# A change to a kernel

A Trainium2 kernel in raw Bass. Each change is traced through the code before it is run; then its result is given, and at the end why.

## The inputs

From the reference program:

~~~python
kernel_name = 'mk_recurrent_d1_jaxref_r2_96d178'
~~~

The reference program's inputs, by name, type and shape:

~~~text
L0_attn_x: float32 [8, 1024, 512]
L0_attn_local_qkv_w: float32 [512, 384]
L0_attn_sparse_qkv_w: float32 [512, 384]
L0_attn_memory_bank: float32 [64, 128]
L0_attn_memory_proj_w: float32 [512, 128]
L0_attn_mem_out_w: float32 [256, 128]
L0_attn_mem_out_b: float32 [128]
L0_attn_pred_in_w: float32 [512, 128]
L0_attn_pred_in_b: float32 [128]
L0_attn_pred1_w: float32 [128, 256]
L0_attn_pred1_b: float32 [256]
L0_attn_pred2_w: float32 [256, 128]
L0_attn_pred2_b: float32 [128]
L0_attn_warboss_w: float32 [512, 512]
L0_attn_warboss_b: float32 [512]
L0_ffn_w1: float32 [512, 2048]
L0_ffn_b1: float32 [2048]
L0_ffn_w2: float32 [2048, 512]
L0_ffn_b2: float32 [512]
~~~

## The kernel

This version passes the check below. Parts that the changes do not touch are left out, as marked.

~~~python
from contextlib import ExitStack
from dataclasses import dataclass
import concourse.bass as bass
from concourse import mybir
F32 = mybir.dt.float32
F32R = mybir.dt.float32r
I32 = mybir.dt.int32
ALU = mybir.AluOpType
ACT = mybir.ActivationFunctionType
AX_X = mybir.AxisListType.X
P = 128
B, S, D = 8, 1024, 512
HD, MEM = 128, 64
WIDTH = 2048
KT = D // P
HALF = 512
TILES = S // P
HTILES = HALF // P
CH = WIDTH // P
TOPK = max(1, int(S * 0.1))
ROUNDS = (TOPK + 7) // 8
ROUNDS_S = (TOPK // 2 + 7) // 8
STEPS = 2 + (2 * ROUNDS - 1) + (2 * ROUNDS_S - 1) + 2
SCALE = HD ** -0.5
EPS = 1e-5
LOWEST, HIGHEST = -3.0e38, 3.0e38
RSQRT_SEED = float(0x5F3759DF)
NEWTON = 3
WARM = 48
MP, PI, QL, QS, KL, KS, VL, VS = range(8)
JOBS = ["mp", "pi", "ql", "ms", "p1a", "p1b", "qs", "kl", "wt", "ks", "p2",
        "tr0", "tr1", "tr2", "tr3", "mo", "v01", "v23"]
FIRST_JOBS = ["mp", "pi", "ql", "ms", "p1a", "p1b", "qs", "kl", "ks", "v01", "wt", "tr0", "p2", "tr1", "mo", "tr2",
              "tr3", "v23"]
BANKS = 6
HALVES = 2 * B
LAST = HALVES - 1
U_KS, U_KL, U_VL, U_VS = 0, 2, 4, 6
T_QL, T_QS, T_MEM, T_PRED = range(4)
def jobs(n):
    return FIRST_JOBS if n == 0 else JOBS
ORDER = [(n, name) for n in range(HALVES) for name in jobs(n) if n < LAST or name[:2] != "tr"]
PLACE = {job: KT + i for i, job in enumerate(ORDER)}
OF_PLACE = {p: job for job, p in PLACE.items()}
def product(nc, out, w_hi, w_lo, x_hi, x_lo, first, last):
    nc.tensor.matmul(out, w_hi, x_hi, start=first, stop=False)
    nc.tensor.matmul(out, w_hi, x_lo, start=False, stop=False)
    return nc.tensor.matmul(out, w_lo, x_hi, start=False, stop=last)
def build(nc, x, w, out):
    xnT_d = nc.dram_tensor("xnT_scratch", [2 * B, P, KT, 2, HALF], F32)
    kv_d = nc.dram_tensor("kv_scratch", [B, P, 8, 2, HALF], F32)
    tile_d = nc.dram_tensor("tile_scratch", [B * TILES, P, 2, 4, P], F32)
    ffn_d = nc.dram_tensor("ffn_scratch", [CH, P, 2, 2, D], F32)
    with ExitStack() as outer:
        def sb(name, shape, dt):
            return outer.enter_context(nc.sbuf_tensor(name, shape, dt))
        def sem(name):
            return outer.enter_context(nc.semaphore(name))
        ident = sb("ident", [P, P], F32)
        ww_hi = sb("ww_hi", [P, KT, D], F32R)
        with nc.sbuf_tensor("ww_raw", [P, KT, D], F32) as ww_raw:
# ... lines 62 to 68 left out
        with nc.sbuf_tensor("ffn", [P, 2, 2, D], F32R) as ffn:
            pass
        shared = Shared(
# ... lines 72 to 74 left out
            scores=outer.enter_context(nc.psum_tensor("scores", [P, S], F32)),
# ... lines 76 to 81 left out
        first = stage1(nc, outer, x, w, xnT_d, kv_d, tile_d, ffn_d, shared)
# ... lines 83 to 85 left out
            def _(sp):
                first.sync(sp)
                second.sync(sp)
            @block.gpsimd
            def _(pool):
                first.gpsimd(pool)
                second.gpsimd(pool)
            @block.scalar
            def _(act):
                first.scalar(act)
                second.scalar(act)
            @block.vector
            def _(dve):
                first.vector(dve)
                second.vector(dve)
            @block.tensor
            def _(pe):
                first.tensor(pe)
                second.tensor(pe)
# ... lines 105 to 112 left out
class Shared:
# ... lines 114 to 134 left out
    kv_st: object
    tiles_st: object
    ks_first: object
    kl_first: object
# ... lines 139 to 156 left out
    def sc(self):
        return self.early[:, 0, :]
    def larger(self):
        return self.early[:, 1, 0:S // 2]
    def smaller(self):
        return self.early[:, 1, S // 2:S]
    def prob(self, i):
        return self.early[:, 2 + i, :]
    def top_l(self):
        return self.ranks[:, 0:8 * ROUNDS]
    def top_s(self):
        return self.ranks[:, 104:105 + 8 * ROUNDS_S]
    def ranked(self):
        return self.ranks[:, 168:169 + 8 * ROUNDS_S]
    def scalars(self):
        kth, nms, mxl, nml = (self.ranks[:, 232:233], self.ranks[:, 234:236], self.ranks[:, 236:237],
                              self.ranks[:, 238:239])
        return kth, nms, mxl, nml, self.ranks[:, 240:242], self.ranks[:, 242:244]
HI, LOW = 0, 1
W1, W2 = 0, 1
def stage1(nc, outer, x, w, xnT_d, kv_d, tile_d, ffn_d, shared):
# ... lines 178 to 180 left out
    scores = shared.scores
    kv_st, tiles_st = shared.kv_st, shared.tiles_st
    XP, PIN, WT = range(3)
    LO = ["xp", "pin", "gelu", "wt"]
    LOW_OF = {"mp": "xp", "pi": "pin", "wt": "wt"}
    KV_SLOT = {"ks": 0, "kl": 1}
    SM_LOADS, BIAS_LOADS = 4, 5
    MIXING_AT, MIXING_BEHIND = (2, 3, 4, 5), "v23"
    FFN_AT = {True: "ks", False: "qs"}
    CONSTS = 3
    LN_VAR = 3
    with ExitStack() as ctx:
        def sb(name, shape, dt):
            return ctx.enter_context(nc.sbuf_tensor(name, shape, dt))
        def sem(name):
            return outer.enter_context(nc.semaphore(name))
        kv_out = sb("kv_out", [P, 4, 2, HALF], F32R)
        tiles_out = sb("tiles_out", [P, HTILES, 2, 4, P], F32R)
        wp_hi = sb("wp_hi", [P, KT, 8 * P], F32R)
        wp_lo = sb("wp_lo", [P, KT, 8 * P], F32R)
# ... lines 201 to 216 left out
        we = sb("we", [P, HTILES, 2, MEM], F32)
        wp = tiles_out[:, :, :, :, :].rearrange("p t i s n -> p t (i s n)").bitcast(F32)
        ffn = shared.ffn
        small = shared.small
# ... lines 221 to 228 left out
        ps = ctx.enter_context(nc.psum_tensor("ps1", [P, BANKS, 512], F32))
        mp_in = sem("mp_in")
        w_in = [sem(f"w_in{k}") for k in range(KT)]
        ww_in = sem("ww_in")
        sm_in = sem("sm_in")
        bias_in = sem("bias_in")
        rows_in = sem("rows_in")
        ffn_in = sem("ffn_in")
        ffn_h = sem("ffn_h")
        ffn_l = sem("ffn_l")
        ffn_st = sem("ffn_st")
        kv_l = sem("kv1_l")
        tiles_l = sem("tiles_l")
        consts = sem("consts")
        w_h = sem("w_h")
        w_split = sem("w_split")
        sm_split = sem("sm_split")
        bkT_ps = sem("bkT_ps")
        bkT_out = sem("bkT_out")
        bkT_split = sem("bkT_split")
        bm_ps = sem("bm_ps")
        bm_out = sem("bm_out")
        bm_split = sem("bm_split")
        x_in = sem("x_in")
        x0_in = [sem(f"x0_in{t}") for t in range(HTILES)]
# ... lines 254 to 270 left out
        def done(n, name):
            return PLACE[n, name] + 1
        def bank(n, name):
            return PLACE[n, name] % BANKS
        def bank_free(n, name):
            p = PLACE[n, name]
            return p - BANKS + 1 if p >= BANKS else None
        def lo(n, name):
            return n * len(LO) + LO.index(name) + 1
        def first(n):
            return n == 0
        def sync(sp):
# ... lines 283 to 293 left out
            def column(name):
                return w[name].rearrange("(p a) -> p a", a=1)
# ... lines 296 to 308 left out
            sp.dma_start(half_bias[:, :], w["warboss_b"].partition_broadcast(P)).then_inc(rows_in, 16)
            sp.dma_start(shared.ww_raw[:, :, :], w["warboss_w"].rearrange("(k p) n -> p k n", p=P)).then_inc(ww_in, 16)
            def load_ffn(chunk):
                raw = ffn[:, :, LOW, :].bitcast(F32)
                sp.dma_start(raw[:, W1, :].rearrange("p (k n) -> p k n", n=P),
                             w["w1"].rearrange("(k p) n -> p k n", p=P)[:, :, bass.ds(chunk * P, P)])\
                    .then_inc(ffn_in, 16)
                sp.dma_start(raw[:, W2, :], w["w2"].rearrange("(c p) n -> p c n", p=P)
                             [:, bass.ds(chunk, 1), :].rearrange("p c n -> p (c n)")).then_inc(ffn_in, 16)
            load_ffn(0)
            def first_tile():
                sp.wait_ge(kv_st, 32 * (LAST - 2))
                sp.wait_ge(tiles_st, 16 * (LAST - 2))
                sp.dma_start(shared.tl0[:, :, :, :].bitcast(F32).rearrange("p i s n -> p (i s n)"),
                             tile_d[0, :, :, :, :].rearrange("p i s n -> p (i s n)")).then_inc(shared.tl0_first, 16)
                sp.dma_start(shared.ks[:, :, :, :].bitcast(F32).rearrange("p u s n -> p (u s n)"),
                             kv_d[0, :, U_KS:U_KS + 2, :, :].rearrange("p u s n -> p (u s n)"))\
                    .then_inc(shared.ks_first, 16)
            def first_local():
                sp.dma_start(shared.kl[:, :, :, :].bitcast(F32).rearrange("p u s n -> p (u s n)"),
                             kv_d[0, :, U_KL:U_KL + 2, :, :].rearrange("p u s n -> p (u s n)"))\
                    .then_inc(shared.kl_first, 16)
            def first_slot():
                sp.wait_ge(job_done, done(LAST - 1, "v23"))
                sp.wait_ge(xnT_st, 16 * LAST)
                sp.dma_start(xnT[:, 0, :, :, :].bitcast(F32).rearrange("p k s n -> p (k s n)"),
                             xnT_d[0, :, :, :, :].rearrange("p k s n -> p (k s n)")).then_inc(shared.xnT_first, 16)
                sp.dma_start(shared.tl1[:, :, :, :].bitcast(F32).rearrange("p i s n -> p (i s n)"),
                             tile_d[1, :, :, :, :].rearrange("p i s n -> p (i s n)")).then_inc(shared.tl1_first, 16)
                sp.dma_start(shared.w10[:, :, :].bitcast(F32).rearrange("p s n -> p (s n)"),
                             ffn_d[0, :, W1, :, :].rearrange("p s n -> p (s n)")).then_inc(shared.w10_first, 16)
                sp.dma_start(shared.w12[:, :, :].bitcast(F32).rearrange("p s n -> p (s n)"),
                             ffn_d[2, :, W1, :, :].rearrange("p s n -> p (s n)")).then_inc(shared.w12_first, 16)
            def first_ffn():
                for to, of, ready in ((shared.w11[:, :, :], ffn_d[1, :, W1, :, :], shared.w11_first),
                                      (shared.w20[:, :, :], ffn_d[0, :, W2, :, :], shared.w20_first)):
                    sp.dma_start(to.bitcast(F32).rearrange("p s n -> p (s n)"),
                                 of.rearrange("p s n -> p (s n)")).then_inc(ready, 16)
            def steps(b):
                for hh in range(2):
                    n = 2 * b + hh
                    def load_half():
                        sp.wait_ge(xn_ready, n + 2)
                        sp.dma_start(xin[:, :, :],
                                     x[bass.ds(b + 1, 1), hh * HALF:(hh + 1) * HALF, :]
                                     .rearrange("a (t p) d -> p (a t) d", p=P)).then_inc(x_in, 16)
                    if n < LAST - 1:
                        load_half()
                    if n == LAST:
                        first_slot()
                    sp.wait_ge(xlo_ready, KT * (n + 1))
                    sp.dma_start(xnT_d[bass.ds(n, 1), :, :, :, :].rearrange("a p k s n -> p (a k s) n"),
                                 xnT[:, hh, :, :, :].bitcast(F32).rearrange("p k s n -> p (k s) n")).then_inc(xnT_st, 16)
                    def store_kv(first_slot):
                        own = slice(first_slot, first_slot + 2)
                        sp.dma_start(kv_d[bass.ds(b, 1), :, :, :, :]
                                     .rearrange("a p (u h) s n -> p (a u) h (s n)", h=2)[:, own, hh, :],
                                     kv_out[:, own, :, :].bitcast(F32).rearrange("p u s n -> p u (s n)")).then_inc(kv_st, 16)
                    if n == LAST - 2:
                        first_tile()
                    if n == LAST - 1:
                        first_local()
                    def store_ffn():
                        sp.wait_ge(ffn_l, n + 1)
                        sp.dma_start(ffn_d[bass.ds(n, 1), :, :, :, :].rearrange("a p i s n -> p (a i s n)"),
                                     ffn[:, :, :, :].bitcast(F32).rearrange("p i s n -> p (i s n)")).then_inc(ffn_st, 16)
                    if not first(n):
                        store_ffn()
                    sp.wait_ge(kv_l, 4 * n + 2)
                    store_kv(0)
                    def store_tiles():
                        sp.wait_ge(tiles_l, 4 * n + 4)
                        sp.dma_start(tile_d[bass.ds(n * HTILES, HTILES), :, :, :, :]
                                     .rearrange("t p i s n -> p t (i s n)"),
                                     tiles_out[:, :, :, :, :].bitcast(F32).rearrange("p t i s n -> p t (i s n)"))\
                            .then_inc(tiles_st, 16)
                    if first(n):
                        store_ffn()
                        store_tiles()
                    sp.wait_ge(ffn_st, 16 * n + 16)
                    if n < LAST:
                        load_ffn(n + 1)
                    else:
                        first_ffn()
                    if not first(n):
                        store_tiles()
                    sp.wait_ge(kv_l, 4 * n + 4)
                    store_kv(2)
            for b in range(B):
                steps(b)
            sp.wait_ge(xnT_st, 16 * 2 * B)
        def gpsimd(pool):
            pool.memset(sm[MEM:P, 6, :], 0.0).then_inc(consts, 1)
            pool.wait_ge(consts, 1)
            pool.memset(ident[:, :], 0.0).then_inc(consts, 1)
            pool.wait_ge(consts, 2)
            pool.affine_select(out=ident[:, :], in_=ident[:, :], compare_op=ALU.not_equal, fill=1.0,
                               base=0, pattern=[[-1, P]], channel_multiplier=1).then_inc(consts, 1)
            def left(value, hi, ready):
                pool.tensor_tensor(value, value.bitcast(F32), hi.bitcast(F32), ALU.subtract).then_inc(ready, 1)
            def steps(b):
                for hh in range(2):
                    n = 2 * b + hh
                    slots = {"ql": T_QL, "qs": T_QS, "kl": "kl", "ks": "ks", "p2": T_PRED, "mo": T_MEM,
                             "v01": 0, "v23": 1}
                    for name in (name for name in jobs(n) if name in slots):
                        slot = slots[name]
                        pool.wait_ge(bank_read, done(n, name))
                        if name in ("kl", "ks"):
                            left(kv_out[:, KV_SLOT[name], LOW, :], kv_out[:, KV_SLOT[name], HI, :], kv_l)
                        elif name in ("v01", "v23"):
                            c = slice(2 * P * slot, 2 * P * (slot + 1))
                            left(kv_out[:, 2:4, LOW, c], kv_out[:, 2:4, HI, c], kv_l)
                        else:
                            left(tiles_out[:, :, LOW, slot, :], tiles_out[:, :, HI, slot, :], tiles_l)
                        if name == FFN_AT[first(n)]:
                            pool.wait_ge(ffn_h, n + 1)
                            left(ffn[:, :, LOW, :], ffn[:, :, HI, :], ffn_l)
            for b in range(B):
                steps(b)
        def scalar(act):
            def weights(k):
                act.wait_ge(w_in[k], 32)
                nc.scalar.activation(wp_hi[:, k, 2 * P:8 * P], wp[:, k, 2 * P:8 * P], ACT.Copy).then_inc(w_h, 1)
            def tokens(k):
                act.wait_ge(job_done, k + 1)
                nc.scalar.activation(xnT[:, 0, k, HI, :], ps[:, k, :], ACT.Copy).then_inc(bank_read, 1)
            for t in (1, 3):
                act.dma_start(xin[:, t, :], x[0, t * P:(t + 1) * P, :]).then_inc(x0_in[t], 16)
# ... lines 438 to 447 left out
            def steps(b):
                for hh in range(2):
                    n = 2 * b + hh
                    for name in jobs(n):
# ... lines 452 to 463 left out
                            for t in range(HTILES):
                                last = nc.scalar.activation(we[:, t, 0, :], mscore[:, t, :], ACT.Exp,
                                                            bias=nmx[:, t:t + 1], accum_out=esum[:, t:t + 1])
                        elif name in ("p1a", "p1b"):
                            c = int(name == "p1b")
                            last = nc.scalar.activation(gelu[:, c, :], src, ACT.Gelu, bias=b_p1[:, c:c + 1])
                        elif name in ("ql", "qs", "p2", "mo"):
                            if name == "ql":
                                if first(n):
                                    act.wait_ge(w_first, 1)
                                    act.wait_ge(w_split, 5)
                                else:
                                    act.wait_ge(tiles_st, 16 * n)
                            slot = {"ql": T_QL, "qs": T_QS, "p2": T_PRED, "mo": T_MEM}[name]
                            value = tiles_out[:, :, LOW, slot, :].bitcast(F32)
                            high = tiles_out[:, :, HI, slot, :]
                            src = src.rearrange("p (t n) -> p t n", n=P)
                            if name in ("p2", "mo"):
                                bias = b_p2 if name == "p2" else b_mo
                                nc.scalar.activation(value, src, ACT.Identity, bias=bias[:, :])
                                last = nc.scalar.activation(high, src, ACT.Identity, bias=bias[:, :])
                            else:
                                nc.scalar.activation(value, src, ACT.Copy)
                                last = nc.scalar.activation(high, src, ACT.Copy)
                        elif name in ("kl", "ks"):
                            if name == "kl":
                                if not first(n):
                                    act.wait_ge(kv_st, 32 * n)
                            nc.scalar.activation(kv_out[:, KV_SLOT[name], LOW, :].bitcast(F32), src, ACT.Copy)
                            last = nc.scalar.activation(kv_out[:, KV_SLOT[name], HI, :], src, ACT.Copy)
                        elif name in ("v01", "v23"):
                            c = slice(2 * P * int(name == "v23"), 2 * P * int(name == "v23") + 2 * P)
                            src = src.rearrange("p (t h n) -> p t h n", t=2, h=2)
                            nc.scalar.activation(kv_out[:, 2:4, LOW, c].bitcast(F32)
                                                 .rearrange("p h (t n) -> p t h n", n=P), src, ACT.Copy)
                            last = nc.scalar.activation(kv_out[:, 2:4, HI, c]
                                                        .rearrange("p h (t n) -> p t h n", n=P), src, ACT.Copy)
                        else:
                            k = int(name[2])
                            if k == 0:
                                act.wait_ge(xlo_ready, KT * (n + 1))
                                if not first(n):
                                    act.wait_ge(xnT_st, 16 * n)
                            last = nc.scalar.activation(xnT[:, 1 - hh, k, HI, :], src, ACT.Copy)
                        last.then_inc(bank_read, 1)
                        if (n, name) == (0, "mp"):
# ... lines 510 to 518 left out
                        if name == MIXING_BEHIND and n in MIXING_AT:
                            k = MIXING_AT.index(n)
                            act.wait_ge(ww_in, 16)
                            nc.scalar.activation(ww_hi[:, k, :], shared.ww_raw[:, k, :], ACT.Copy).then_inc(ww_h, 1)
                        if (n, name) == (LAST - 1, "qs"):
                            act.wait_ge(shared.ss_done, 1)
                            nc.scalar.activation(shared.sc(), scores[:, :], ACT.Copy, scale=SCALE)\
                                .then_inc(shared.sc_ready, 1)
                        if (n, name) == (LAST, "pi"):
                            act.wait_ge(shared.nml_ready, 1)
                            nc.scalar.activation(shared.prob(0), scores[:, :], ACT.Exp, bias=nml[:, :], scale=SCALE,
                                                 accum_out=sums[:, 0:1]).then_inc(shared.el_ready, 1)
                            act.wait_ge(shared.nms_ready, 1)
                            nc.scalar.activation(shared.prob(1), shared.sc(), ACT.Exp, bias=nms[:, 0:1])\
                                .then_inc(shared.es_ready, 1)
                        if (n, name) == (LAST, "mo"):
                            act.wait_ge(shared.invl_ready, 1)
                            nc.scalar.activation(shared.prob(0), shared.prob(0), ACT.Copy, scale=inv[:, 0:1])\
                                .then_inc(shared.pl_ready, 1)
                        if name == FFN_AT[first(n)]:
                            act.wait_ge(ffn_in, 32 * n + 32)
                            nc.scalar.activation(ffn[:, :, HI, :], ffn[:, :, LOW, :].bitcast(F32), ACT.Copy)\
                                .then_inc(ffn_h, 1)
            for b in range(B):
                steps(b)
        def vector(dve):
            def subtract(out, value, hi):
                return nc.vector.tensor_tensor(out, value, hi.bitcast(F32), ALU.subtract)
            def layer_norm_parts(n):
                if not first(n):
                    nc.vector.sem_clear(ln_step)
                if not first(n):
                    dve.wait_ge(x_in, 16 * n)
                step = [0]
                def link(ins):
                    ins.then_inc(ln_step, 1)
                    step[0] = step[0] + 1
                    dve.wait_ge(ln_step, step[0])
# ... lines 557 to 588 left out
            def layer_norm(n):
                for _ in layer_norm_parts(n):
                    pass
# ... lines 592 to 597 left out
            for k in range(KT):
                dve.wait_ge(bank_read, k + 1)
                subtract(xnT[:, 0, k, LOW, :], ps[:, k, :], xnT[:, 0, k, HI, :])\
                    .then_inc(xlo_ready, 1)
            def low_weights(m, size):
                c = slice(m * P, (m + size) * P)
                subtract(wp_lo[:, :, c], wp[:, :, c], wp_hi[:, :, c]).then_inc(w_split, 1)
            dve.wait_ge(w_h, 1 + KT)
            low_weights(QL, 1)
            low_weights(QS, 1)
            def small_weights():
                dve.wait_ge(sm_in, 16 * SM_LOADS)
                dve.wait_ge(consts, CONSTS)
                nc.vector.tensor_copy(sm_hi[:, :, :], sm[:, 0:6, :]).then_inc(sm_split, 1)
                dve.wait_ge(sm_split, 1)
                subtract(sm_lo[:, :, :], sm[:, 0:6, :], sm_hi[:, :, :]).then_inc(sm_split, 1)
            top_l, top_s, ranked = shared.top_l(), shared.top_s(), shared.ranked()
            larger, smaller, step = shared.larger(), shared.smaller(), shared.step
            def first_search():
                done = [1]
                def count(ins):
                    ins.then_inc(step, 1)
                    done[0] += 1
                    return done[0]
# ... lines 622 to 627 left out
                for r in range(ROUNDS):
                    own = slice(8 * r, 8 * r + 8)
                    dve.wait_ge(step, l_step)
                    l_step = count(nc.vector.max(top_l[:, own], larger[:, :]))
                    if r < ROUNDS_S:
                        own_s = slice(1 + 8 * r, 9 + 8 * r)
                        dve.wait_ge(step, s_step)
                        s_step = count(nc.vector.max(top_s[:, own_s], smaller[:, :]))
                    if r < ROUNDS - 1:
                        dve.wait_ge(step, l_step)
                        l_step = count(nc.vector.match_replace(larger[:, :], top_l[:, own], larger[:, :], LOWEST))
                    if r < ROUNDS_S - 1:
                        dve.wait_ge(step, s_step)
# ... lines 641 to 654 left out
            def steps(b):
                for hh in range(2):
# ... lines 657 to 671 left out
                    if n in parts:
                        next(parts[n])
                    if n == LAST:
                        dve.wait_ge(shared.sl_done, 1)
                        nc.vector.tensor_reduce(mxl[:, :], scores[:, :], AX_X, ALU.max).then_inc(shared.nml_step, 1)
# ... lines 677 to 680 left out
                    part = ps[:, bank(n, "ms"), :].rearrange("p (t i m) -> p t i m", i=2, m=MEM)
                    nc.vector.tensor_copy(mscore[:, :, :], part[:, :, 1, :]).then_inc(ms_step, 1)
                    dve.wait_ge(ms_step, 2 * n + 1)
                    nc.vector.tensor_tensor(mscore[:, :, :], mscore[:, :, :], part[:, :, 0, :], ALU.add)\
# ... lines 685 to 723 left out
                    for k in range(KT):
                        dve.wait_ge(bank_read, done(n, f"tr{k}"))
                        subtract(xnT[:, 1 - hh, k, LOW, :], ps[:, bank(n, f"tr{k}"), :],
                                 xnT[:, 1 - hh, k, HI, :]).then_inc(xlo_ready, 1)
                    if first(n):
                        dve.wait_ge(rows_in, 16 * 2)
# ... lines 730 to 741 left out
        def tensor(pe):
            def transposes(k, bk):
                for t in range(HTILES):
                    last = nc.tensor.transpose(ps[:, bk, t * P:(t + 1) * P], xn[:, t, k * P:(k + 1) * P],
                                               ident[:, :])
                return last
# ... lines 748 to 750 left out
            def first_transposes(t, k):
                return nc.tensor.transpose(ps[:, k, t * P:(t + 1) * P], xn[:, t, k * P:(k + 1) * P], ident[:, :])
# ... lines 753 to 783 left out
            def bank_projection():
                pe.wait_ge(bkT_split, 1)
                pe.wait_ge(sm_split, 2)
                product(nc, scores[:, 0:P], bkT_s[:, 0, :, :], bkT_s[:, 1, :, :], sm_hi[:, 1, :],
                        sm_lo[:, 1, :], True, True).then_inc(bm_ps, 1)
            def first_scores(slot, keys, ready):
                tl0 = shared.tl0
                for j in range(2):
                    last = product(nc, scores[:, j * 512:(j + 1) * 512], tl0[:, HI, slot, :], tl0[:, LOW, slot, :],
                                   keys[:, j, HI, :], keys[:, j, LOW, :], True, True)
                last.then_inc(ready, 1)
# ... lines 795 to 885 left out
def stage2(nc, outer, x, xnT_d, kv_d, tile_d, ffn_d, shared, out):
# ... lines 887 to 889 left out
    HC = CH // HTILES
    BC = 2 * CH
    W1_RING, W2_RING, TL_RING = 2, 4, 4
    kv_st, tiles_st = shared.kv_st, shared.tiles_st
    SLOTS = B * TILES
    CHUNKS = HALVES * CH
    with ExitStack() as ctx:
        def sb(name, shape, dt):
            return ctx.enter_context(nc.sbuf_tensor(name, shape, dt))
        def sem(name):
            return outer.enter_context(nc.semaphore(name))
# ... lines 901 to 922 left out
        hid = ctx.enter_context(nc.psum_tensor("hid", [P, HALF], F32))
        o = ctx.enter_context(nc.psum_tensor("o", [P, D], F32))
        acc = ctx.enter_context(nc.psum_tensor("acc", [P, HTILES, D], F32))
# ... lines 926 to 956 left out
        R_SUMS, R_GATE = 1, 4
        R_MAX, R_INVERSE = (5, 2, 5, 3), (6, 3, 6, 4)
        R_MIX_EVEN, R_MIX_ODD = 1, (None, 5, None, 7)
        def known_first(v, least):
            return v < least
        def mixed_of(m):
            return pT[:, 0, :] if m == SLOTS - 1 else mixed[:, m % 3, :]
        def h_of(C, c):
            if C >= CHUNKS - 2:
                return xnT[:, 0, c % 2, HI, :], xnT[:, 0, c % 2, LOW, :]
            return h_hi[:, c % 2, :], h_lo[:, c % 2, :]
        def head_raw():
            return pT[:, 0, :]
        def last_tanh(t):
            return sc[t // 2][:, (t % 2) * D:(t % 2 + 1) * D]
        def residual_of(m):
            return {SLOTS - 2: larger, SLOTS - 1: smaller}[m] if m >= SLOTS - 2 else xin[:, m % 2, :]
        def sync(sp):
            def load_w1(C, c):
                if C >= CHUNKS:
                    return
                sp.wait_ge(f1_done, C - W1_RING + 1)
                sp.dma_start(w1[c % W1_RING].bitcast(F32).rearrange("p s n -> p (s n)"),
                             ffn_d[c % CH, :, W1, :, :].rearrange("p s n -> p (s n)"))\
                    .then_inc(w1_in[c % W1_RING], 16)
            def load_w2(C, c):
                if C >= CHUNKS:
                    return
                if not known_first(C, W2_RING):
                    sp.wait_ge(f2_done, C - W2_RING + 1)
                sp.dma_start(w2[c % W2_RING].bitcast(F32).rearrange("p s n -> p (s n)"),
                             ffn_d[c % CH, :, W2, :, :].rearrange("p s n -> p (s n)"))\
                    .then_inc(w2_in[c % W2_RING], 16)
            def load_kv(unit, src):
                sp.dma_start(units[unit][:, :, :, :].bitcast(F32).rearrange("p u s n -> p (u s n)"),
                             kv_d[bass.ds(src, 1), :, unit:unit + 2, :, :]
                             .rearrange("a p u s n -> p (a u s n)")).then_inc(kv_in[unit], 16)
            def load_xn(h, parity, src):
                if not known_first(h, 2):
                    sp.wait_ge(f1_done, CH * (h - 1))
                for k in range(KT):
                    sp.dma_start(xnT[:, parity, k, :, :].bitcast(F32).rearrange("p s n -> p (s n)"),
                                 xnT_d[bass.ds(src, 1), :, k, :, :].rearrange("a p s n -> p (a s n)"))\
                        .then_inc(xnT_in[parity][k], 16)
            def load_tl(m, T, src):
                if not known_first(m, TL_RING):
                    sp.wait_ge(mix_done, m - TL_RING + 1)
                sp.dma_start(tl[T % TL_RING][:, :, :, :].bitcast(F32).rearrange("p i s n -> p (i s n)"),
                             tile_d[bass.ds(src, 1), :, :, :, :].rearrange("a p i s n -> p (a i s n)"))\
                    .then_inc(tl_in[T % TL_RING], 16)
            def load_x(m):
                b, T = m // TILES, m % TILES
                if m >= SLOTS - 2:
                    sp.wait_ge(masked, SLOTS)
                elif not known_first(m, 2):
                    sp.wait_ge(fin_ready, m - 1)
                ready = xr_last[T % 2] if m >= SLOTS - 2 else xr_in[T % 2]
                sp.dma_start(residual_of(m), x[b, T * P:(T + 1) * P, :]).then_inc(ready, 16)
            def store(m):
                b, T = m // TILES, m % TILES
                if m < SLOTS - HTILES:
                    sp.wait_ge(fin_ready, m + 1)
                else:
                    sp.wait_ge(fin_last, m + 1 + HTILES - SLOTS)
                sp.dma_start(out[b, T * P:(T + 1) * P, :], gate[:, T % HTILES, :]).then_inc(out_st[T % HTILES], 16)
            def slot(m):
                b, T, F = m // TILES, m % TILES, m - 1
                C = c = HC * F
                nb = b + 1
                def finished():
                    if not known_first(m, 5):
                        store(m - 5)
                    if not known_first(m, 3):
                        load_x(m - 3)
                    if m + 2 < SLOTS:
                        load_tl(m + 2, T + 2, m + 2)
# ... lines 1033 to 1035 left out
                if T == 0 and b < B:
                    sp.wait_ge(pv_done, m - 1)
                    load_kv(U_VL, b)
                if m > 1:
                    load_w1(C + 2, c + 2)
                    load_w2(C + 3, c + 3)
                if F % TILES == 1:
                    load_xn(2 * (F // TILES) + 1, 1, 2 * (F // TILES) + 1)
                if F % TILES == HTILES + 1 and F // TILES < B - 1:
                    load_xn(2 * (F // TILES) + 2, 0, 2 * (F // TILES) + 2)
                load_w1(C + 3, c + 3)
                if m == 1:
                    sp.wait_ge(tiles_st, 16 * HALVES)
                    load_w2(1, 1)
                    sp.wait_ge(kv_st, 32 * HALVES)
                    load_kv(U_VL, 0)
                    load_tl(2, 2, 2)
                    load_w2(2, 2)
                    load_w2(3, 3)
                if T == TILES - 1 and nb < B:
                    sp.wait_ge(sl_done, m + 1)
                    load_kv(U_KL, nb)
                load_w2(C + 4, c + 4)
                if T % 2 == 1:
                    finished()
# ... lines 1061 to 1071 left out
            for m in range(1, SLOTS + 1):
                slot(m)
            for m in (SLOTS - 2, SLOTS - 1):
                load_x(m)
# ... lines 1076 to 1079 left out
        def scalar(act):
            def sparse_scores(m, parity):
                act.wait_ge(ss_done, m + 1)
                if not known_first(m, 2):
                    act.wait_ge(masked, m - 1)
                nc.scalar.activation(sc[parity], scores[:, :], ACT.Copy, scale=SCALE).then_inc(sc_ready, 1)
            def chunk(C, c):
                act.wait_ge(f1_done, C + 1)
                if not known_first(C, 2):
                    act.wait_ge(h_l, C - 1)
                    if C < CHUNKS - 2:
                        act.wait_ge(f2_done, C - 1)
                bias = b1[:, c % CH:c % CH + 1]
                src = o if C == 1 else hid
                nc.scalar.activation(h32[:, c % 2, :], src[:, :], ACT.Relu, bias=bias)
                nc.scalar.activation(h_of(C, c)[0], src[:, :], ACT.Relu, bias=bias).then_inc(h_h, 1)
            def transposed(g, t):
# ... lines 1097 to 1100 left out
                for j in range(2):
                    if not known_first(i, 1):
                        act.wait_ge(pT_l, 2 * i - 1 + j)
                    c = slice(j * 512, (j + 1) * 512)
                    nc.scalar.activation(pT[:, j, :], scores[:, c], ACT.Copy)
                    nc.scalar.activation(pT_s[:, j * HTILES:(j + 1) * HTILES, HI, t, :],
                                         scores[:, c].rearrange("p (t n) -> p t n", n=P), ACT.Copy)\
                        .then_inc(pT_h, 1)
            def head_out(g, head):
                act.wait_ge(pv_done, g + 1)
                act.wait_ge(pT_l, 4 * g + 4)
                nc.scalar.activation(head_raw(), o[:, :], ACT.Copy).then_inc(at_h, 1)
            def gates(m, t):
                act.wait_ge(sum_ready, m + 1)
                if not known_first(m, 1):
                    act.wait_ge(gate_ready, m)
                nc.scalar.activation(th[:, :], gate[:, t, :], ACT.Tanh,
                                     scale=0.5).then_inc(tanh_ready, 1)
            def sparse_probabilities(m, own):
                act.wait_ge(invs_ready, m + 1)
                nc.scalar.activation(prob[own], prob[own], ACT.Copy, scale=inv[:, 1:2]).then_inc(ps_ready, 1)
            def sparse_exponents(m, T):
                act.wait_ge(nms_ready, m + 1)
                nc.scalar.activation(prob[1 + T % 2], sc[T % 2], ACT.Exp,
                                     bias=nms[:, T % 2:T % 2 + 1]).then_inc(es_ready, 1)
            def local_exponents(m):
                act.wait_ge(nml_ready, m + 1)
                nc.scalar.activation(prob[0], scores[:, :], ACT.Exp, bias=nml[:, :], scale=SCALE,
                                     accum_out=sums[:, 0:1]).then_inc(el_ready, 1)
            def local_probabilities(m):
                act.wait_ge(invl_ready, m + 1)
                nc.scalar.activation(prob[0], prob[0], ACT.Copy, scale=inv[:, 0:1])\
                    .then_inc(pl_ready, 1)
            def slot(m):
                T, F = m % TILES, m - 1
                C = c = HC * F
# ... lines 1137 to 1164 left out
            for m in range(1, SLOTS):
                slot(m)
            last = SLOTS - 1
            C = c = HC * last
# ... lines 1169 to 1182 left out
        def gpsimd(pool):
            def lo(out_, value, hi_, ready):
                return nc.gpsimd.tensor_tensor(out_, value, hi_.bitcast(F32), ALU.subtract).then_inc(ready, 1)
            def chunk(C, c):
                pool.wait_ge(h_h, C + 1)
                high, low = h_of(C, c)
                lo(low, h32[:, c % 2, :], high, h_l)
            def transposed(g, t):
                i = 2 * g + t
                for j in range(2):
                    pool.wait_ge(pT_h, 2 * i + j + 1)
                    half = slice(j * HTILES, (j + 1) * HTILES)
                    lo(pT_s[:, half, LOW, t, :], pT[:, j, :].rearrange("p (t n) -> p t n", n=P),
                       pT_s[:, half, HI, t, :], pT_l)
            def head_out(g, head):
                pool.wait_ge(at_h, g + 1)
                at, second = head_raw()[:, 0:2 * P], head_raw()[:, 2 * P:4 * P]
                nc.gpsimd.tensor_tensor(at, at, second, ALU.add).then_inc(at_step, 1)
                pool.wait_ge(at_step, 2 * g + 1)
                nc.gpsimd.tensor_copy(at_hi[:, head, :], at).then_inc(at_step, 1)
                pool.wait_ge(at_step, 2 * g + 2)
                lo(at_lo[:, head, :], at, at_hi[:, head, :], at_l)
            def residual(m):
                t = m % HTILES
                pool.wait_ge(gate_ready, m + 1)
                pool.wait_ge(mix_ready, m + 1)
                nc.gpsimd.tensor_tensor(gate[:, t, :], gate[:, t, :], mixed_of(m), ALU.mult)\
                    .then_inc(prod_ready, 1)
                pool.wait_ge(prod_ready, m + 1)
                pool.wait_ge(xr_in[m % 2], 8 * (m - m % 2) + 16)
                nc.gpsimd.tensor_tensor(gate[:, t, :], gate[:, t, :], residual_of(m), ALU.add)\
                    .then_inc(fin_ready, 1)
            def slot(m):
                C = c = HC * (m - 1)
# ... lines 1217 to 1235 left out
        def vector(dve):
            def apply_threshold(m, T):
                dve.wait_ge(step, 1 + STEPS * (T + 1))
                dve.wait_ge(es_ready, m + 1)
                nc.vector.scalar_tensor_tensor(out=prob[1 + T % 2], in0=sc[T % 2], scalar=kth[:, :],
                                               in1=prob[1 + T % 2], op0=ALU.is_ge, op1=ALU.mult,
                                               accum_out=sums[:, 1:2]).then_inc(masked, 1)
                dve.wait_ge(masked, m + 1)
                nc.vector.reciprocal(inv[:, 1:2], sums[:, 1:2]).then_inc(invs_ready, 1)
            def sums_of_half(h, tiles=range(HTILES)):
                for t in tiles:
                    if t < HTILES - 1:
                        dve.wait_ge(ffn_done, (HTILES - 1) * h + t + 1)
                    else:
                        dve.wait_ge(f2_done, CH * (h + 1))
                    if not known_first(h, 1):
                        dve.wait_ge(out_st[t], 16 * h)
                    nc.vector.tensor_tensor(gate[:, t, :], acc[:, t, :], b2[:, :], ALU.add).then_inc(sum_ready, 1)
            def gates(m, t):
                dve.wait_ge(tanh_ready, m + 1)
                nc.vector.scalar_tensor_tensor(out=gate[:, t, :], in0=th[:, :], scalar=1.0, in1=gate[:, t, :],
                                               op0=ALU.add, op1=ALU.mult).then_inc(gate_ready, 1)
            def mix(m):
                dve.wait_ge(mix_done, m + 1)
                if not known_first(m, 3) and m < SLOTS - 1:
                    dve.wait_ge(prod_ready, m - 2)
                nc.vector.scalar_tensor_tensor(out=mixed_of(m), in0=o[:, :], scalar=0.5, in1=half_bias[:, :],
                                               op0=ALU.mult, op1=ALU.add).then_inc(mix_ready, 1)
            def full_max(m):
                dve.wait_ge(sl_done, m + 1)
                nc.vector.tensor_reduce(mxl[:, :], scores[:, :], AX_X, ALU.max).then_inc(nml_step, 1)
                dve.wait_ge(nml_step, m + 1)
                nc.vector.tensor_scalar(nml[:, :], mxl[:, :], -SCALE, None, ALU.mult).then_inc(nml_ready, 1)
            def full_inverse(m):
                dve.wait_ge(el_ready, m + 1)
                nc.vector.reciprocal(inv[:, 0:1], sums[:, 0:1]).then_inc(invl_ready, 1)
# ... lines 1272 to 1274 left out
                def count(ins):
                    ins.then_inc(step, 1)
                    done[0] += 1
                    return done[0]
# ... lines 1279 to 1320 left out
            def slot(m):
                T = m % TILES
                apply_threshold(m - 1, (T - 1) % TILES)
                if T == 0:
                    nc.vector.sem_clear(step)
                    nc.vector.memset(top_s[:, 0:1], HIGHEST).then_inc(step, 1)
                    dve.wait_ge(step, 1)
                search(m, T)
# ... lines 1329 to 1353 left out
        def tensor(pe):
            def f1(C, c, h):
                r, parity = c % W1_RING, (c // CH) % 2
                if C == 0:
                    pe.wait_ge(shared.bank_read, PLACE[LAST, "wt"] + 1)
                    pe.wait_ge(shared.w10_first, 16)
                    pe.wait_ge(shared.xnT_first, 16)
                elif C == 1:
                    pe.wait_ge(shared.bank_read, PLACE[LAST, "ks"] + 1)
                    pe.wait_ge(shared.w11_first, 16)
                elif C == 2:
# ... lines 1365 to 1378 left out
            def f2(C, c, h, tiles=range(HTILES)):
# ... lines 1380 to 1386 left out
                for t in tiles:
# ... lines 1388 to 1394 left out
                    elif c % CH == CH - 1:
                        last.then_inc(ffn_done, 1)
            def head_scores(r, slot, unit, done):
                for j in range(2):
                    last = product(nc, scores[:, j * 512:(j + 1) * 512], tl[r][:, HI, slot, :],
                                   tl[r][:, LOW, slot, :], units[unit][:, j, HI, :], units[unit][:, j, LOW, :],
                                   True, True)
                last.then_inc(done, 1)
            def transposes(own):
                for j in range(TILES):
                    last = nc.tensor.transpose(scores[:, j * P:(j + 1) * P], prob[own][:, j * P:(j + 1) * P],
                                               ident[:, :])
                last.then_inc(tr_done, 1)
# ... lines 1408 to 1421 left out
            def mix(m, r):
                n = slice((r % 2) * P, (r % 2 + 1) * P)
                for j in range(2):
                    product(nc, o[:, :], at_hi[:, j, n], at_lo[:, j, n], ww_hi[:, j, :], ww_lo[:, j, :],
                            j == 0, False)
                for j in (T_MEM, T_PRED):
                    last = product(nc, o[:, :], tl[r][:, HI, j, :], tl[r][:, LOW, j, :], ww_hi[:, j, :],
                                   ww_lo[:, j, :], False, j == T_PRED)
                last.then_inc(mix_done, 1)
            def sparse_scores(m, T, b):
                r = T % TL_RING
                if m == 1:
                    pe.wait_ge(shared.tl1_first, 16)
                else:
                    pe.wait_ge(tl_in[r], 16 * (m // TL_RING) + (16 if r > 1 else 0))
                if T == 0:
                    pe.wait_ge(kv_in[U_KS], 16 * b)
                head_scores(r, T_QS, U_KS, ss_done)
            def slot(m):
                b, T, F = m // TILES, m % TILES, m - 1
                C, c = HC * F, HC * (F % TILES)
# ... lines 1443 to 1528 left out
def program(nc, ins, out):
    names = {n.removeprefix("L0_attn_").removeprefix("L0_ffn_"): a for n, a in ins.items()}
    build(nc, names["x"], names, out)
_OUT = ((B, S, D), "float32")
_ORDER = ["L0_attn_x", "L0_attn_local_qkv_w", "L0_attn_sparse_qkv_w", "L0_attn_memory_bank",
# ... lines 1534 to 1536 left out
def kernel(**inputs):
# ... lines 1538 to 1543 left out
    for name in _ORDER:
        a = _np.ascontiguousarray(inputs[name])
        arrays[f"in_{name}"] = a
        args[name] = nc.dram_tensor(f"in_{name}", a.shape, _mybir.dt.from_np(a.dtype), kind="ExternalInput").ap()
    shape, dtype = _OUT
    out = nc.dram_tensor("out_0", shape, _mybir.dt.from_np(_np.dtype(dtype)), kind="ExternalOutput").ap()
# ... lines 1550 to 1553 left out
~~~

## The check

Each version is built for the chip and then run in the instruction-level simulator with its race detector on. The run must end, and the outputs must be finite and agree with the reference within bounds. A version can fail by a data race, a semaphore race, a deadlock, NaN or inf, wrong values, a read of memory that it has not written, or a refusal by the build. The simulator fills memory that was never written with NaN and refuses most reads of bytes that still belong to an earlier tile. The race detector takes semaphore waits and drains, with what follows from them, as order. Queue order serves between TensorE's matmuls and transposes, except in the row-tile case below; on another engine it does not order a compute instruction's write after an earlier compute instruction's read, whatever the distance. It also counts as data races, when nothing orders them, two engines on one PSUM bank and 32-partition quadrant, reads included; two matmuls from different row tiles of one tiling mode into one bank and quadrant; and two Pool instructions in which different Q7 cores both read or both write the same 16 partitions, the cores being counted from each operand's start partition. A wait on an engine's compute instruction covers its earlier compute instructions. Most reads of SBUF or PSUM bytes last written under another tensor's name are refused, padding included.

## Change 1, to the kernel above

~~~diff
--- before.py
+++ after.py
@@ -318,7 +318,7 @@
             load_ffn(0)
             def first_tile():
                 sp.wait_ge(kv_st, 32 * (LAST - 2))
-                sp.wait_ge(tiles_st, 16 * (LAST - 2))
+                sp.wait_ge(tiles_st, 16 * (LAST - 2) + 48)
                 sp.dma_start(shared.tl0[:, :, :, :].bitcast(F32).rearrange("p i s n -> p (i s n)"),
                              tile_d[0, :, :, :, :].rearrange("p i s n -> p (i s n)")).then_inc(shared.tl0_first, 16)
                 sp.dma_start(shared.ks[:, :, :, :].bitcast(F32).rearrange("p u s n -> p (u s n)"),
@@ -372,26 +372,35 @@
                         sp.wait_ge(ffn_l, n + 1)
                         sp.dma_start(ffn_d[bass.ds(n, 1), :, :, :, :].rearrange("a p i s n -> p (a i s n)"),
                                      ffn[:, :, :, :].bitcast(F32).rearrange("p i s n -> p (i s n)")).then_inc(ffn_st, 16)
-                    if not first(n):
+                    def store_first_tiles(slot):
+                        own = slice(slot, slot + 2)
+                        for part in (HI, LOW):
+                            sp.dma_start(tile_d[bass.ds(n * HTILES, HTILES), :, part, own, :]
+                                         .rearrange("t p i n -> p t (i n)"),
+                                         tiles_out[:, :, part, own, :].bitcast(F32).rearrange("p t i n -> p t (i n)"))\
+                                .then_inc(tiles_st, 16)
+                    if first(n):
+                        sp.wait_ge(tiles_l, 2)
+                        store_first_tiles(0)
+                    else:
                         store_ffn()
                     sp.wait_ge(kv_l, 4 * n + 2)
                     store_kv(0)
-                    def store_tiles():
-                        sp.wait_ge(tiles_l, 4 * n + 4)
-                        sp.dma_start(tile_d[bass.ds(n * HTILES, HTILES), :, :, :, :]
-                                     .rearrange("t p i s n -> p t (i s n)"),
-                                     tiles_out[:, :, :, :, :].bitcast(F32).rearrange("p t i s n -> p t (i s n)"))\
-                            .then_inc(tiles_st, 16)
                     if first(n):
                         store_ffn()
-                        store_tiles()
+                        sp.wait_ge(tiles_l, 4)
+                        store_first_tiles(2)
                     sp.wait_ge(ffn_st, 16 * n + 16)
                     if n < LAST:
                         load_ffn(n + 1)
                     else:
                         first_ffn()
                     if not first(n):
-                        store_tiles()
+                        sp.wait_ge(tiles_l, 4 * n + 4)
+                        sp.dma_start(tile_d[bass.ds(n * HTILES, HTILES), :, :, :, :]
+                                     .rearrange("t p i s n -> p t (i s n)"),
+                                     tiles_out[:, :, :, :, :].bitcast(F32).rearrange("p t i s n -> p t (i s n)"))\
+                            .then_inc(tiles_st, 16)
                     sp.wait_ge(kv_l, 4 * n + 4)
                     store_kv(2)
             for b in range(B):
@@ -421,7 +430,7 @@
                             left(kv_out[:, 2:4, LOW, c], kv_out[:, 2:4, HI, c], kv_l)
                         else:
                             left(tiles_out[:, :, LOW, slot, :], tiles_out[:, :, HI, slot, :], tiles_l)
-                        if name == FFN_AT[first(n)]:
+                        if name == FFN_AT[n < 2]:
                             pool.wait_ge(ffn_h, n + 1)
                             left(ffn[:, :, LOW, :], ffn[:, :, HI, :], ffn_l)
             for b in range(B):
@@ -473,8 +482,10 @@
                                     act.wait_ge(w_first, 1)
                                     act.wait_ge(w_split, 5)
                                 else:
-                                    act.wait_ge(tiles_st, 16 * n)
+                                    act.wait_ge(tiles_st, 16 * n + (48 if n > 1 else 16))
                             slot = {"ql": T_QL, "qs": T_QS, "p2": T_PRED, "mo": T_MEM}[name]
+                            if (n, name) == (1, "p2"):
+                                act.wait_ge(tiles_st, 64)
                             value = tiles_out[:, :, LOW, slot, :].bitcast(F32)
                             high = tiles_out[:, :, HI, slot, :]
                             src = src.rearrange("p (t n) -> p t n", n=P)
@@ -535,7 +546,7 @@
                             act.wait_ge(shared.invl_ready, 1)
                             nc.scalar.activation(shared.prob(0), shared.prob(0), ACT.Copy, scale=inv[:, 0:1])\
                                 .then_inc(shared.pl_ready, 1)
-                        if name == FFN_AT[first(n)]:
+                        if name == FFN_AT[n < 2]:
                             act.wait_ge(ffn_in, 32 * n + 32)
                             nc.scalar.activation(ffn[:, :, HI, :], ffn[:, :, LOW, :].bitcast(F32), ACT.Copy)\
                                 .then_inc(ffn_h, 1)
@@ -1045,7 +1056,7 @@
                     load_xn(2 * (F // TILES) + 2, 0, 2 * (F // TILES) + 2)
                 load_w1(C + 3, c + 3)
                 if m == 1:
-                    sp.wait_ge(tiles_st, 16 * HALVES)
+                    sp.wait_ge(tiles_st, 16 * HALVES + 48)
                     load_w2(1, 1)
                     sp.wait_ge(kv_st, 32 * HALVES)
                     load_kv(U_VL, 0)
~~~

### Trace

1. The diff, hunk by hunk.
 - `first_tile`: the wait on `tiles_st` rises by 48.
 - SP `steps`: for n = 0 the single tile store becomes four DMAs, two slots by HI/LOW each. The first pair goes out after `tiles_l` 2, before `kv_l`; the second goes out after `store_ffn` and `tiles_l` 4. For n > 0 the store is inlined unchanged.
 - Pool `steps`: the FFN split for n = 1 moves from "qs" to "ks".
 - ACT, tile jobs: the `ql` wait becomes 32 for n = 1 and 16n + 48 for n > 1. A new wait for 64 stands before (1, "p2").
 - ACT, FFN high part: the same move as on Pool.
 - Stage 2, m == 1: the wait becomes 16 * HALVES + 48.

2. Count of `tiles_st`. Half 0 adds 4 × 16 = 64 and every later half adds 16, so after n halves the total is 16n + 48. At n = 2 ACT waits for 80 = 64 + 16. At n = 15 it waits for 288 = 64 + 14·16. `first_tile` runs at n = 13 with 208 + 48 = 256 = 64 + 12·16, which is everything issued by then. Stage 2 waits for 256 + 48 = 304 = 64 + 15·16. All printed waits agree. Other uses of `tiles_st` in left-out lines cannot be judged.

3. Slots in half 0. `FIRST_JOBS` gives the tile jobs in the order ql, qs, p2, mo. Pool increments `tiles_l` in that order: T_QL = 0 and T_QS = 1 at counts 1 and 2, then T_PRED = 3 and T_MEM = 2 at counts 3 and 4. `store_first_tiles(0)` takes slots 0 and 1 after count 2. `store_first_tiles(2)` takes slots 2 and 3 after count 4. HI was written by ACT before Pool's `bank_read` wait, so `tiles_l` covers HI too. Every stored byte is written first.

4. Shapes. `tile_d[4 tiles, :, part, own, :]` is [4, 128, 2, 128], rearranged to [128, 4, 256]. Slots i and i+1 are adjacent, with step 128 over rows of 128, so `(i n)` merges. `tiles_out[:, :, part, own, :]` is [128, 4, 2, 128] and becomes the same shape. The partition is dim 0 on the SBUF side and the last dim is contiguous at 1 KiB. Two slot pairs by two parts cover the [2, 4] block once, with no overlap in DRAM.

5. Do ACT and Pool collide with the first pair in flight in half 0? They next write slots 3 and 2 of `tiles_out`, while the DMAs read slots 0 and 1. These bytes are disjoint. `wp` aliases the same buffer, but ACT waits `w_split` 5 before the first `ql`, ahead of all stores. No fault here.

6. Deadlock in half 0? SP waits `tiles_l` 2, then `kv_l` 2, `ffn_l` 1, `tiles_l` 4, `ffn_st` 16 and `kv_l` 4. Pool produces ql, qs, then kl, ks, the FFN part, v01, p2, mo, v23. The new early wait needs only qs, and the printed ACT and Pool jobs up to qs need no store from SP. Nothing turns back on itself.

7. Half 1 with FFN at "ks". Both engines use `FFN_AT[n < 2]`, so `ffn_h` 2 is produced and awaited at the same job. ACT waits `ffn_in` 64, and `load_ffn(1)` is issued in SP's half 0 after `ffn_st` 16. SP's `store_ffn` waits `ffn_l` 2 and then `kv_l` 6. Pool passes kl and ks on the way to the FFN, needing `kv_st` 32 from half 0 through ACT. SP issues `store_kv(2)` of half 0 before entering half 1, so the chain closes.

8. Is the FFN buffer safe? ACT overwrites ffn HI only after `ffn_in` 64, which follows `ffn_st` 16 on SP, so the earlier store is complete. Pool's LOW write waits `ffn_h` 2. At n = 2 the job returns to "qs" and waits `ffn_in` 96, loaded after `ffn_st` 32. This holds too.

9. Reuse of the tile buffer in half 1. `ql` waits 32 and then overwrites slot 0; `qs` overwrites slot 1. `p2` waits 64 before slot 3, and `mo` follows on the same engine for slot 2. Pool's LOW writes follow ACT through `bank_read`. The 64 is the full total, because half 1's store needs `tiles_l` 8, which comes later. That part is exact.

10. Can the wait for 32 be met by the wrong DMAs? ACT reaches (1, "ql") after (0, "v23"), while SP may issue the second pair once `tiles_l` is 4. So up to 64 can be in flight against a wait for 32. SP never waits on `tiles_st` between the pairs. The Trainium skill, on DMA completion order, states that completion is not FIFO per issuing engine and that two DMAs sharing a semaphore can fill each other's count. On silicon terms alone this is a genuine weakness, and it would be a C.

11. Does the check count it so? A printed relation bears on its model. At tr0 of half n ACT waits `xnT_st` 16n, meaning stores 0..n-1. SP issues store n on `xlo_ready` KT(n+1), the count ACT awaits there as well. For n = 1 stores 0 and 1 can both be in flight against a wait for 16. All of SP's printed waits between them are on `xlo_ready`, `xn_ready`, `kv_l`, `tiles_l`, `ffn_l` and `ffn_st`, none on `xnT_st`. That wait protects an SBUF buffer against overwrite exactly as the tile wait does, and it stands in a version the race detector accepted. This points to same-queue DMA increments being taken in order. Left-out lines of `steps` or `layer_norm_parts` might order those stores another way, so the inference is not certain.

12. With increments in queue order, 32 means that the HI and LOW stores of slots 0 and 1 have both finished. Those are the bytes that `ql` and `qs` overwrite. All four stores are issued by SP, so no second queue mixes into the count.

13. Weighing. Counts, slots, shapes, FFN placement and progress all close. The riskiest access is ACT's (1, "ql") write to `tiles_out` behind the wait for 32. It is closed by `act.wait_ge(tiles_st, 16 * n + (48 if n > 1 else 16))` only if one queue's increments count in order, as the `xnT_st` wait suggests. The forecast is a pass, with a semaphore race as the main alternative.

Verdict before the run: it passes the check (chance of passing: 62 in 100).

### Result

The version failed with a semaphore race.

~~~text
SemaphoreRace: Activation (I-4016) waits for semaphore $102 tiles_st >= 32, which can be met by SP (I-85) (incremented it to 16), SP (I-86) (incremented it to 32) and also by SP (I-92) (incremented it to 48), SP (I-93) (incremented it to 64): on hardware the wait may pass after either.
~~~

## Trying a fix

Step 10 found this fault: I-4016 is the (1, "ql") wait for 32; I-85 and I-86 are the first pair, I-92 and I-93 the second, on one `tiles_st`. The second pair must be issued after 32 is reached; an SP wait there supplies that order without another semaphore.

~~~diff
--- before.py
+++ after.py
@@ -390,4 +390,5 @@
                         store_ffn()
                         sp.wait_ge(tiles_l, 4)
+                        sp.wait_ge(tiles_st, 32)
                         store_first_tiles(2)
                     sp.wait_ge(ffn_st, 16 * n + 16)
~~~

The second pair's increments now follow the two that the wait for 32 counts, so they cannot stand in for them. The first pair needs only `tiles_l` 2, already met, so SP's new wait closes no cycle. The waits for 64 and above count every store issued before them. Left-out lines could hide a second fault, such as one from the moved FFN split, but its printed chain closes, so a pass is likely. Chance of passing: 90 in 100.

The patched version passed the check.

The run confirms that the added wait removes the race and brings no deadlock; the patched version was not run on a chip. It cures the fault and gives up the overlap of the two pairs. The split stores and the FFN move stay, neither tested alone. "must be issued after 32 is reached" is too strong: a separate semaphore for the first pair would let both pairs stay in flight.

## Why change 1 failed

Among equal DMA increments on one semaphore, one that a wait does not count is safe only when ordered after that wait or after the increments counted. The Trainium skill's page on DMA gives the chip's side: engines finish independently, so some may have finished all four stores while another has not finished the first pair. The failing version was not run on a chip, so no corruption was shown. Before the change, 16n was a full total: store n needs `tiles_l` 4n + 4, fed by later ACT jobs.

The trace in hindsight. Step 10 found the exact fault. Step 11 argued it away by assuming that "same-queue DMA increments being taken in order" followed from the `xnT_st` wait, and steps 12 and 13 built on that. Step 11's own proviso, that left-out lines might order those stores, already made the analogy weak.

Its claim that xnT "stores 0 and 1 can both be in flight" is also false by the Trainium skill's page on DMA. SP waits for `ffn_st` 16 after it has issued xnT store 0 and the FFN store, and before it issues xnT store 1. Both earlier stores span 128 partitions and so use all 16 engines, and each engine's increment lands only after that engine's earlier writes. No such wait on a later DMA stands between the two pairs of tile stores in the failing version. Whether this is why the detector accepts the `xnT_st` wait, no message shows.

Better evidence was printed. The `kv_st` wait for `32 * n` at "kl" is a full total, as the old `ql` wait was. The change's wait for 32 out of 64 broke that pattern, while its wait for 64 at (1, "p2") kept it.

Step 2's "All printed waits agree" checked totals only; at n = 1 the wait is a partial count. The patched version keeps that partial count and makes it safe by ordering the later stores after it.

To carry over. When one DMA store is split into several on the same semaphore, check for each wait which increments it does not count. Each of those must be ordered after the wait or after the increments that the wait counts, and issue from one queue alone does not give that order. A wait on SP before the later DMAs can give it; otherwise count the full total or use a separate semaphore.
